# A change to a kernel

A Trainium2 kernel in raw Bass for eight cores. Each change is traced through the code before it is run; then its result is given, and at the end why.

## The inputs

From the reference program:

~~~python
kernel_name = 'mk_cond_resid_d1_seqx_r2_9ccacd'
_drawn_inputs = setup_inputs
def setup_inputs(seed: int=0):
    np.random.seed(seed)
    _w = jnp.asarray
    def _rec_inputs():
        import jax
        import jax.numpy as jnp
        _rk = jax.random.key(seed)
        x = -0.000125 + 0.9999 * jax.random.normal(jax.random.fold_in(_rk, 1), (4, 1024, 512), jnp.float32)
        _lenS = 1024 - jax.random.randint(jax.random.fold_in(_rk, 7), (4,), 0, max(1, 1024 // 4) + 1, jnp.int32)
        _lenS2 = 1024 - jax.random.randint(jax.random.fold_in(_rk, 8), (4,), 0, max(1, 1024 // 4) + 1, jnp.int32)
        cond_1024 = 0.00782532 + 1.00527 * jax.random.normal(jax.random.fold_in(_rk, 11), (4, 512), jnp.float32)
        return (x, cond_1024)
    x, cond_1024 = _rec_inputs()
    def _L0_cond_setup():
        import jax, jax.numpy as jnp
        import numpy as np
        NHID = 512
        NHEAD = 16
        HEAD_DIM = 64
        B, L = (8, 2048)
        key = jax.random.key(seed)
        ks = jax.random.split(key, 12)
        s_in = 1.0 / np.sqrt(NHID)
        s_o = 1.0 / np.sqrt(NHEAD * HEAD_DIM)
        return {'x': jax.random.normal(ks[0], (B, L, NHID), dtype=jnp.float32), 'ax': jax.random.normal(ks[1], (B, NHID), dtype=jnp.float32), 'WQ_w': jax.random.normal(ks[2], (NHID, NHEAD * HEAD_DIM), dtype=jnp.float32) * s_in, 'WQ_b': jnp.zeros((NHEAD * HEAD_DIM,), dtype=jnp.float32), 'WK_w': jax.random.normal(ks[3], (NHID, NHEAD * HEAD_DIM), dtype=jnp.float32) * s_in, 'WK_b': jnp.zeros((NHEAD * HEAD_DIM,), dtype=jnp.float32), 'WV_w': jax.random.normal(ks[4], (NHID, NHEAD * HEAD_DIM), dtype=jnp.float32) * s_in, 'WV_b': jnp.zeros((NHEAD * HEAD_DIM,), dtype=jnp.float32), 'WO_w': jax.random.normal(ks[5], (NHEAD * HEAD_DIM, NHID), dtype=jnp.float32) * s_o, 'WO_b': jnp.zeros((NHID,), dtype=jnp.float32)}
    _L0_cond_all = _L0_cond_setup()
    _L0_cond_in = {k: v for k, v in _L0_cond_all.items() if k in ('WQ_w', 'WQ_b', 'WK_w', 'WK_b', 'WV_w', 'WV_b', 'WO_w', 'WO_b')}
    del _L0_cond_all
    return {'x': x, 'cond_1024': cond_1024, 'L0_cond_WQ_w': _L0_cond_in['WQ_w'], 'L0_cond_WQ_b': _L0_cond_in['WQ_b'], 'L0_cond_WK_w': _L0_cond_in['WK_w'], 'L0_cond_WK_b': _L0_cond_in['WK_b'], 'L0_cond_WV_w': _L0_cond_in['WV_w'], 'L0_cond_WV_b': _L0_cond_in['WV_b'], 'L0_cond_WO_w': _L0_cond_in['WO_w'], 'L0_cond_WO_b': _L0_cond_in['WO_b']}
def setup_inputs(seed=0):
    import zlib
    import numpy as np
    out = dict(_drawn_inputs(seed))
    spreads = {'L0_cond_WQ_b': (0.0, 0.1),
     'L0_cond_WK_b': (0.0, 0.1),
     'L0_cond_WV_b': (0.0, 0.301),
     'L0_cond_WO_b': (0.0, 0.1)}
    factors = {}
    for name, (base, spread) in spreads.items():
        noise = np.random.default_rng([zlib.crc32(name.encode()), seed]).standard_normal(out[name].shape)
        drawn = base * np.exp(spread * noise) if base else spread * noise
        out[name] = jnp.asarray(drawn.astype(out[name].dtype))
    for name, factor in factors.items():
        out[name] = (out[name] * factor).astype(out[name].dtype)
    return out
~~~

## The kernel

This version passes the check below.

~~~python
from contextlib import ExitStack
from itertools import islice
import concourse.bass as bass
from concourse import mybir
F32 = mybir.dt.float32
F32R = mybir.dt.float32r
ALU = mybir.AluOpType
AX = mybir.AxisListType
ACT = mybir.ActivationFunctionType
P = 128
CORES = 8
BATCHES = 4
TOK = 512
HALF = TOK // 2
C = 512
KC = C // P
HEADS = 16
HD = 64
CH = HEADS * HD
NC = CH // P
LANES = P // HEADS
STRIP = 32
GROUPS = P // STRIP
GT = HALF // GROUPS
BANK = 512
TAPS = 3
XCOLS = HALF + 2
XPAD = 264
SCALE = HD ** -0.5
RING = 8
S_SLOTS = 4
V_SLOTS = 4
PAIRS = 3
VALS = 4
TILES = TOK // P
X_PIECES = (KC, 1)
X_DONE = (0, X_PIECES[0])
WARM = 10
WARM_BETWEEN = 2
ITEMS = [(w, c) for c in range(NC) for w in "kq"] + [("v", c) for c in range(NC)]
ITEMS += [("o", c) for c in range(NC)] + [("x", t) for t in range(TILES)]
ORDER = {item: n for n, item in enumerate(ITEMS)}
SPLIT = [i for i in ITEMS if i[0] in "kqo"]
DVE_LOW = [("k", 0), ("q", 0)]
POOL_LOW = [i for i in SPLIT if i not in DVE_LOW]
LAST_COLS = (slice(0, C // 2), slice(C // 2, C))
LAST_CS = (NC - 2, NC - 1)
SUMMED = 7
FIRST_COLLECTS = 1 + NC - SUMMED
POOL_COND = [4, 5, 6, 7]
DVE_COND = [c for c in range(NC) if c not in POOL_COND]
DVE_SUMS = [(1, 0), (1, NC - 1)]
def build(nc, xT, wts, cond_rows, bo_rows, biases_in, tables_in, out):
    with ExitStack() as ctx:
        def sb(name, shape, dt=F32):
            return ctx.enter_context(nc.sbuf_tensor(name, shape, dt))
        def ps(name, shape):
            return ctx.enter_context(nc.psum_tensor(name, shape, F32))
        def sem(name):
            return ctx.enter_context(nc.semaphore(name))
        w_hi = {w: sb(f"w{w}_hi", [P, NC, C], F32R) for w in "kqo"}
        w_lo = {w: sb(f"w{w}_lo", [P, NC, C], F32R) for w in "kqo"}
        raw = sb("raw", [P, RING, C])
        x_raw = sb("x_raw", [P, 2, KC, XPAD])
        x_hi, x_lo = sb("x_hi", [P, 2, KC, XCOLS], F32R), sb("x_lo", [P, 2, KC, XCOLS], F32R)
        keys = sb("keys", [P, NC, TOK + 2])
        first_score_term = sb("first_score_term", [P, TAPS + 1, HALF])
        score_terms_apart = sb("score_terms_apart", [P, S_SLOTS - 2, TAPS, HALF])
        score_term = [first_score_term[:], score_terms_apart[:, 0], score_terms_apart[:, 1],
                      x_raw[:, 0].rearrange("p k n -> p (k n)")[:, 0:TAPS * HALF].rearrange("p (j n) -> p j n", j=TAPS)]
        value_terms_apart = sb("value_terms_apart", [P, V_SLOTS - 1, TAPS, HALF])
        value_term = [value_terms_apart[:, n] for n in range(V_SLOTS - 1)]
        value_term.append(x_raw[:, 1].rearrange("p k n -> p (k n)")[:, 0:TAPS * HALF].rearrange("p (j n) -> p j n", j=TAPS))
        peak = sb("peak", [P, GT])
        expd = sb("expd", [P, TAPS + 1, GT])
        norm = sb("norm", [P, GT])
        whole_alpha = sb("whole_alpha", [P, TAPS, GT])
        group_alpha = sb("group_alpha", [P, TAPS, GT], F32R)
        pair_value = sb("pair_value", [P, PAIRS, HALF])
        value = sb("value", [P, VALS, HALF])
        att0_hi, att0_lo = sb("att0_hi", [P, NC, HALF], F32R), sb("att0_lo", [P, NC, HALF], F32R)
        att_hi = [att0_hi[:], w_hi["k"].rearrange("p c n -> p (c n)")[:, 0:NC * HALF].rearrange("p (c n) -> p c n", c=NC)]
        att_lo = [att0_lo[:], w_lo["k"].rearrange("p c n -> p (c n)")[:, 0:NC * HALF].rearrange("p (c n) -> p c n", c=NC)]
        cond = sb("cond", [P, C])
        biases = sb("biases", [P, 3, NC])
        bq, bk, bv = (biases[:, n, :] for n in range(3))
        tables = sb("tables", [P, STRIP + 1 + P + GROUPS])
        collect = tables[:, 0:STRIP + 1]
        low_rows = collect[:, STRIP:STRIP + 1]
        strip_spread = tables[:, STRIP + 1:STRIP + 1 + P]
        in_strip = tables[:, STRIP + 1 + P:STRIP + 1 + P + GROUPS]
        spread = sb("spread", [P, GROUPS, P], F32R)
        neg_bk = sb("neg_bk", [P, NC])
        neg_cond_key = sb("neg_cond_key", [P, NC])
        cond_key = sb("cond_key", [P, NC])
        cond_value = sb("cond_value", [P, NC])
        cond_value_biased = sb("cond_value_biased", [P, NC])
        key_to_value = sb("key_to_value", [P, NC])
        warm = att0_lo[:, 0, 0:P]
        warm_exp = value[:, 0, 0:1]
        ps_k = [ps(f"ps_k{n}", [P, C]) for n in range(2)]
        ps_q = [ps(f"ps_q{n}", [P, C]) for n in range(2)]
        ps_s = ps("ps_s", [P, 2 * C])
        ps_o0 = [ps(f"ps_o{n}", [P, C]) for n in range(2)]
        ps_o = [ps_o0[0], ps_q[0], ps_k[0], ps_k[1]]
        last_out = ps_q[1][:, LAST_COLS[0]]
        logits = [ps_o0[h][:, 0:(TAPS + 1) * GT].rearrange("p (j n) -> p j n", j=TAPS + 1) for h in range(2)]
        inverse = [ps_o0[h][:, (TAPS + 1) * GT:(TAPS + 2) * GT] for h in range(2)]
        high_alpha = [ps_o0[h][:, (TAPS + 2) * GT:(2 * TAPS + 2) * GT].rearrange("p (j n) -> p j n", j=TAPS)
                      for h in range(2)]
        cond_row = ps_o0[1][:]
        alpha = ps_s[:, 0:TAPS * HALF].rearrange("p (j n) -> p j n", j=TAPS)
        score_sum = alpha
        raw_in = [sem(f"raw_in{s}") for s in range(RING)]
        x_in = [[sem(f"x_in{h}{n}") for n in range(2)] for h in range(2)]
        small_in = sem("small_in")
        cond_in = sem("cond_in")
        tables_in_sb = sem("tables_in_sb")
        spread_ready = sem("spread_ready")
        stored = sem("stored")
        warm_set = sem("warm_set")
        w_hi_ready = sem("w_hi_ready")
        w_low_dve = sem("w_low_dve")
        w_low_pool = sem("w_low_pool")
        x_hi_ready = sem("x_hi_ready")
        x_low_ready = sem("x_low_ready")
        second_x_low_ready = sem("second_x_low_ready")
        neg_bk_ready = sem("neg_bk_ready")
        neg_cond_ready = sem("neg_cond_ready")
        k_done = sem("k_done")
        q_done = sem("q_done")
        k_ready = sem("k_ready")
        cond_row_ready = sem("cond_row_ready")
        score_term_ready = sem("score_term_ready")
        score_sum_ready = sem("score_sum_ready")
        scores_collected = sem("scores_collected")
        value_term_ready = sem("value_term_ready")
        pair_ready = sem("pair_ready")
        pool_value_ready = sem("pool_value_ready")
        alpha_ready = sem("alpha_ready")
        dve_step = sem("dve_step")
        shifted_ready = sem("shifted_ready")
        exp_ready = sem("exp_ready")
        group_alpha_ready = sem("group_alpha_ready")
        own_value_ready = sem("own_value_ready")
        cond_value_ready = sem("cond_value_ready")
        key_to_value_ready = sem("key_to_value_ready")
        pool_step = sem("pool_step")
        wv_used = sem("wv_used")
        cond_product_ready = sem("cond_product_ready")
        cond_summed = sem("cond_summed")
        att_hi_ready = sem("att_hi_ready")
        att_ready = sem("att_ready")
        resid_ready = sem("resid_ready")
        o_done = sem("o_done")
        out_ready = sem("out_ready")
        block = ctx.enter_context(nc.Block())
        HALVES = [(h, c) for h in range(2) for c in range(NC)]
        SEQ = {hc: n for n, hc in enumerate(HALVES)}
        POOL_SUMS = [hc for hc in HALVES if hc not in DVE_SUMS]
        def value_summed(h, c):
            if (h, c) in DVE_SUMS:
                return own_value_ready, DVE_SUMS.index((h, c)) + 1
            return pool_value_ready, POOL_SUMS.index((h, c)) + 1
        def low_done(item):
            if item in POOL_LOW:
                return w_low_pool, POOL_LOW.index(item) + 1
            return w_low_dve, DVE_LOW.index(item) + 1
        def cond_value_done(c):
            if c in POOL_COND:
                return cond_summed, POOL_COND.index(c) + 1
            return wv_used, DVE_COND.index(c) + 1
        def raw_slot(item):
            n = ORDER[item]
            return raw[:, n % RING, :]
        def raw_arrived(item):
            n = ORDER[item]
            return raw_in[n % RING], 16 * (n // RING + 1)
        def window(c, h):
            first = keys[:, c, h * HALF:(h + 1) * HALF]
            return bass.AP(first.tensor, first.offset, [list(first.ap[0]), [1, TAPS], [1, HALF]])
        def x_piece(h, n):
            return slice(n * KC // X_PIECES[h], (n + 1) * KC // X_PIECES[h])
        def each_tap(row, taps=TAPS):
            return row.unsqueeze(1).to_broadcast([P, taps, row.shape[-1]])
        def group(g):
            return slice(g * GT, (g + 1) * GT)
        @block.sync
        def _(sp):
            def load(item):
                n = ORDER[item]
                if n >= RING:
                    before = ITEMS[n - RING]
                    if before[0] == "v":
                        sp.wait_ge(*cond_value_done(before[1]))
                    else:
                        sp.wait_ge(*low_done(before))
                sp.dma_start(raw_slot(item), wts[item[0]][item[1]]).then_inc(raw_in[n % RING], 16)
            def load_x(h, n):
                k = slice(n * KC // 2, (n + 1) * KC // 2)
                sp.dma_start(x_raw[:, h, k, :], xT[h, n]).then_inc(x_in[h][n], 16)
            load(("k", 0))
            load_x(0, 0)
            load(("q", 0))
            load_x(0, 1)
            sp.wait_ge(x_in[0][0], 16)
            sp.dma_start(biases[:], biases_in).then_inc(small_in, 16)
            for item in ITEMS[2:]:
                load(item)
                if item == ("q", NC - 1):
                    load_x(1, 0)
                    load_x(1, 1)
                if item == ("q", 3):
                    sp.dma_start(tables[:], tables_in).then_inc(tables_in_sb, 16)
                if item == ("q", NC - 2):
                    sp.dma_start(cond[:], cond_rows).then_inc(cond_in, 16)
            for t in range(TILES - 1):
                sp.wait_ge(out_ready, t + 1)
                sp.dma_start(out[t], raw_slot(("x", t))).then_inc(stored, 16)
            for n, cols in enumerate(LAST_COLS):
                sp.wait_ge(out_ready, TILES + n)
                sp.dma_start(out[TILES - 1][:, cols], raw_slot(("x", TILES - 1))[:, cols]).then_inc(stored, 16)
            sp.wait_ge(stored, 16 * (TILES - 1 + len(LAST_COLS)))
        @block.tensor
        def _(pe):
            def three_passes(dst, stat, mov, before=(), ks=range(KC)):
                for a, b in ((0, 0), (0, 1), (1, 0)):
                    for k in ks:
                        for wait in before:
                            if wait[0] == (a, b, k):
                                pe.wait_ge(*wait[1:])
                        mm = pe.matmul(dst, stat[a](k), mov[b](k), start=(a, b, k) == (0, 0, 0),
                                       stop=(a, b, k) == (1, 0, KC - 1))
                return mm
            def warm_up(count):
                for _ in range(count):
                    pe.matmul(ps_o[0][:], warm, warm.unsqueeze(1).to_broadcast([P, C // P, P]), start=True, stop=True)
            def weights(w, c):
                return [lambda k, part=part: part[w][:, c, k * P:(k + 1) * P] for part in (w_hi, w_lo)]
            def tokens(h, cols):
                return [lambda k, part=part: part[:, h, k, cols] for part in (x_hi, x_lo)]
            X_WAITS = [((0, b, k), ready, k + 1) for b, ready in enumerate((x_hi_ready, x_low_ready)) for k in range(KC)]
            def keys_of(h, c, ks=range(KC)):
                n = SEQ[h, c]
                before = []
                if h == 0 and ks[0] == 0:
                    pe.wait_ge(w_hi_ready, SPLIT.index(("k", c)) + 1)
                    before.append(((1, 0, 0), *low_done(("k", c))))
                if n == 0:
                    before += X_WAITS
                if (h, c) == (1, 0):
                    before.append(((0, 1, 0), second_x_low_ready, 1))
                if n >= 2:
                    pe.wait_ge(k_ready, n - 1)
                cols = slice(0, XCOLS) if h == 0 else slice(1, HALF + 1)
                dst = ps_k[n % 2][:, 0:XCOLS if h == 0 else HALF]
                mm = three_passes(dst, weights("k", c), tokens(h, cols), before, ks)
                if ks[-1] == KC - 1:
                    mm.then_inc(k_done, 1)
            def queries_of(h, c, ks=range(KC)):
                n = SEQ[h, c]
                before = []
                if h == 0 and ks[0] == 0:
                    pe.wait_ge(w_hi_ready, SPLIT.index(("q", c)) + 1)
                    before.append(((1, 0, 0), *low_done(("q", c))))
                if n >= 2:
                    pe.wait_ge(score_term_ready, n - 1)
                cols = slice(1, HALF + 1) if h == 0 else slice(0, HALF)
                mm = three_passes(ps_q[n % 2][:, 0:HALF], weights("q", c), tokens(h, cols), before, ks)
                if ks[-1] == KC - 1:
                    mm.then_inc(q_done, 1)
            def collect_scores(h, c):
                n = SEQ[h, c]
                first = c == 0
                if h == 0 and c < SUMMED:
                    pe.wait_ge(tables_in_sb, 16)
                    pe.wait_ge(score_sum_ready, SUMMED - 1)
                    src, first = score_term[0], True
                else:
                    if h == 1 and c == 0:
                        pe.wait_ge(wv_used, len(DVE_COND))
                    pe.wait_ge(score_term_ready, n + 1)
                    src = score_term[n % S_SLOTS]
                taps = TAPS + 1 if first else TAPS
                for g in range(GROUPS):
                    mm = pe.matmul(logits[h][g * STRIP:(g + 1) * STRIP, 0:taps], collect[:, 0:STRIP], src[:, 0:taps, group(g)],
                                   start=first, stop=c == NC - 1)
                mm.then_inc(scores_collected, 1)
            def spread_weights(h):
                if h == 0:
                    pe.wait_ge(spread_ready, GROUPS)
                else:
                    pe.wait_ge(value_term_ready, NC)
                pe.wait_ge(group_alpha_ready, h + 1)
                for g in range(GROUPS):
                    pe.matmul(alpha[:, 0:2, group(g)], spread[:, g, :], group_alpha[:, 0:2, :], start=True, stop=True)
                for g in range(GROUPS):
                    mm = pe.matmul(alpha[:, 2, group(g)], spread[:, g, :], group_alpha[:, 2, :], start=True, stop=True)
                mm.then_inc(alpha_ready, 1)
            def last_rows_of(c, n):
                pe.wait_ge(att_ready, SEQ[1, c] + 1)
                dst = (ps_o[TILES - 1][:, LAST_COLS[0]], last_out)[n]
                hi, lo = (part[1][:, c, P:2 * P] for part in (att_hi, att_lo))
                wo_high, wo_low = (part["o"][:, c, LAST_COLS[n]] for part in (w_hi, w_lo))
                pe.matmul(dst, hi, wo_high, start=n == 1 and c == LAST_CS[0], stop=False)
                pe.matmul(dst, hi, wo_low, start=False, stop=False)
                mm = pe.matmul(dst, lo, wo_high, start=False, stop=c == NC - 1)
                if c == NC - 1:
                    mm.then_inc(o_done, 1)
            def output_of(h, c, t):
                pe.wait_ge(att_hi_ready, SEQ[h, c] + 1)
                if h == 0 and t == 0:
                    pe.wait_ge(w_hi_ready, SPLIT.index(("o", c)) + 1)
                    pe.wait_ge(*low_done(("o", c)))
                dst = ps_o[2 * h + t][:]
                hi, lo = (part[h][:, c, t * P:(t + 1) * P] for part in (att_hi, att_lo))
                pe.matmul(dst, hi, w_hi["o"][:, c, :], start=c == 0, stop=False)
                pe.matmul(dst, hi, w_lo["o"][:, c, :], start=False, stop=False)
                if t == 0:
                    pe.wait_ge(att_ready, SEQ[h, c] + 1)
                mm = pe.matmul(dst, lo, w_hi["o"][:, c, :], start=False, stop=c == NC - 1)
                if c == NC - 1:
                    mm.then_inc(o_done, 1)
            pe.wait_ge(warm_set, 1)
            warm_up(WARM)
            first, second = range(KC // 2), range(KC // 2, KC)
            keys_of(0, 0, first)
            warm_up(WARM_BETWEEN)
            queries_of(0, 0, first)
            keys_of(0, 0, second)
            queries_of(0, 0, second)
            for c in range(1, NC):
                keys_of(0, c)
                queries_of(0, c)
            pe.wait_ge(x_hi_ready, sum(X_PIECES))
            for c in range(NC):
                keys_of(1, c)
                if c == 0:
                    for cc in range(SUMMED - 1, NC):
                        collect_scores(0, cc)
                if c == 4:
                    for cc in range(4):
                        collect_scores(1, cc)
                if c == 7:
                    for cc in range(4, 7):
                        collect_scores(1, cc)
                if c == 2:
                    spread_weights(0)
                queries_of(1, c)
            for c in range(NC - 1):
                output_of(0, c, 0)
                if c == 1:
                    collect_scores(1, NC - 1)
            pe.wait_ge(score_term_ready, 2 * NC)
            output_of(0, 0, 1)
            output_of(0, 1, 1)
            spread_weights(1)
            output_of(0, NC - 1, 0)
            for c in range(2, NC - 2):
                output_of(0, c, 1)
            pe.wait_ge(k_ready, 2 * NC)
            fill = {1: NC - 2, 3: NC - 1}
            for c in range(NC - 2):
                output_of(1, c, 0)
                output_of(1, c, 1)
                if c in fill:
                    output_of(0, fill[c], 1)
            for c in LAST_CS:
                output_of(1, c, 0)
            for n in range(len(LAST_COLS)):
                for c in LAST_CS:
                    last_rows_of(c, n)
        @block.scalar
        def _(act):
            def weight_high(item):
                w, c = item
                act.wait_ge(*raw_arrived(item))
                act.activation(w_hi[w][:, c, :], raw_slot(item), ACT.Copy).then_inc(w_hi_ready, 1)
            def x_high(h, n):
                k = x_piece(h, n)
                for part in range(2):
                    if k.start <= part * KC // 2 < k.stop:
                        act.wait_ge(x_in[h][part], 16)
                act.activation(x_hi[:, h, k, :], x_raw[:, h, k, 0:XCOLS], ACT.Copy).then_inc(x_hi_ready, 1)
            def keys_out(h, c):
                n = SEQ[h, c]
                act.wait_ge(k_done, n + 1)
                if h == 0:
                    act.activation(neg_cond_key[:, c:c + 1], ps_k[n % 2][:, 0:1], ACT.Copy,
                                   scale=-1.0).then_inc(neg_cond_ready, 1)
                    if c == 0:
                        act.wait_ge(neg_bk_ready, 1)
                    act.activation(keys[:, c, 0:1], ps_k[n % 2][:, 0:1], ACT.Identity, scale=-1.0,
                                   bias=neg_bk[:, c:c + 1])
                    act.wait_ge(neg_cond_ready, c + 1)
                    src, dst = ps_k[n % 2][:, 1:XCOLS], keys[:, c, 1:XCOLS]
                else:
                    src, dst = ps_k[n % 2][:, 0:HALF], keys[:, c, XCOLS:XCOLS + HALF]
                act.activation(dst, src, ACT.Identity, bias=neg_cond_key[:, c:c + 1]).then_inc(k_ready, 1)
            def cond_sum(c):
                act.wait_ge(cond_product_ready, POOL_COND.index(c) + 1)
                act.activation(raw_slot(("v", c)), raw_slot(("v", c)), ACT.Copy,
                               accum_out=cond_value[:, c:c + 1]).then_inc(cond_summed, 1)
            def exp_of(h):
                act.wait_ge(shifted_ready, h + 1)
                act.activation(expd[:], expd[:], ACT.Exp, scale=-SCALE).then_inc(exp_ready, 1)
            def value_high(h, c):
                act.wait_ge(*value_summed(h, c))
                if h == 0 and c == 0:
                    act.wait_ge(cond_value_ready, 1)
                act.activation(att_hi[h][:, c, :], value[:, SEQ[h, c] % VALS, :], ACT.Identity,
                               bias=cond_value_biased[:, c:c + 1]).then_inc(att_hi_ready, 1)
            act.wait_ge(warm_set, 2)
            act.activation(warm_exp, warm_exp, ACT.Exp)
            weight_high(("k", 0))
            ahead = iter(SPLIT[1:])
            x_high(0, 0)
            x_high(0, 1)
            weight_high(next(ahead))
            x_high(0, 2)
            x_high(0, 3)
            for _ in range(2):
                weight_high(next(ahead))
            for c in range(NC):
                keys_out(0, c)
                if c < NC - 2:
                    for _ in range(2):
                        weight_high(next(ahead))
                if c == 4:
                    act.wait_ge(cond_in, 16)
                    act.activation(cond_row, cond[:], ACT.Copy).then_inc(cond_row_ready, 1)
                if c == 5:
                    x_high(1, 0)
            act.wait_ge(tables_in_sb, 16)
            for g in range(GROUPS):
                act.activation(spread[:, g, :], strip_spread, ACT.Copy, scale=in_strip[:, g:g + 1]).then_inc(spread_ready, 1)
            exp_of(0)
            for c in range(NC):
                keys_out(1, c)
                if c == 0:
                    for cc in POOL_COND:
                        cond_sum(cc)
                if c >= 3:
                    value_high(0, c - 3)
                for item in islice(ahead, 2 if c == 0 else 1):
                    weight_high(item)
            value_high(0, 5)
            value_high(0, 6)
            exp_of(1)
            value_high(0, 7)
            for c in range(NC):
                value_high(1, c)
        @block.vector
        def _(dve):
            steps = [0]
            def step(ins):
                steps[0] += 1
                ins.then_inc(dve_step, 1)
                return steps[0]
            def weight_low(item):
                w, c = item
                dve.wait_ge(w_hi_ready, SPLIT.index(item) + 1)
                dve.tensor_tensor(w_lo[w][:, c, :], raw_slot(item), w_hi[w][:, c, :].bitcast(F32),
                                  ALU.subtract).then_inc(w_low_dve, 1)
            def x_low(n):
                k = x_piece(0, n)
                dve.wait_ge(x_hi_ready, n + 1)
                dve.tensor_tensor(x_lo[:, 0, k, :], x_raw[:, 0, k, 0:XCOLS], x_hi[:, 0, k, :].bitcast(F32),
                                  ALU.subtract).then_inc(x_low_ready, 1)
            def score_terms(h, c):
                n = SEQ[h, c]
                dst = score_sum if n == 0 else score_term[n % S_SLOTS][:, 0:TAPS]
                if h == 0 and c >= S_SLOTS + 1:
                    dve.wait_ge(score_sum_ready, c - S_SLOTS)
                if h == 1:
                    dve.wait_ge(scores_collected, FIRST_COLLECTS + max(c - S_SLOTS + 1, 0))
                dve.wait_ge(q_done, n + 1)
                dve.wait_ge(k_ready, n + 1)
                if n == 0:
                    dve.wait_ge(small_in, 16)
                dve.scalar_tensor_tensor(dst, each_tap(ps_q[n % 2][:, 0:HALF]),
                                         bq[:, c:c + 1], window(c, h), ALU.add, ALU.mult).then_inc(score_term_ready, 1)
            def sum_scores(c):
                dve.wait_ge(score_term_ready, c + 1)
                if c > 1:
                    dve.wait_ge(score_sum_ready, c - 1)
                dst = score_term[0][:, 0:TAPS] if c == SUMMED - 1 else score_sum
                dve.tensor_tensor(dst, score_sum, score_term[c % S_SLOTS][:, 0:TAPS],
                                  ALU.add).then_inc(score_sum_ready, 1)
            def value_terms(h, c):
                if c == 0:
                    dve.wait_ge(alpha_ready, h + 1)
                    dve.wait_ge(key_to_value_ready, 1)
                n = SEQ[h, c]
                if n >= V_SLOTS:
                    dve.wait_ge(*value_summed(*HALVES[n - V_SLOTS]))
                dve.scalar_tensor_tensor(value_term[n % V_SLOTS], window(c, h), key_to_value[:, c:c + 1], alpha,
                                         ALU.add, ALU.mult).then_inc(value_term_ready, 1)
            def own_value(h, c):
                dve.wait_ge(value_term_ready, SEQ[h, c] + 1)
                if SEQ[h, c] >= VALS:
                    dve.wait_ge(att_ready, SEQ[h, c] - VALS + 1)
                dve.tensor_reduce(value[:, SEQ[h, c] % VALS, :], value_term[SEQ[h, c] % V_SLOTS].rearrange("p j n -> p n j"), AX.X,
                                  ALU.add).then_inc(own_value_ready, 1)
            def value_low(h, c):
                dve.wait_ge(att_hi_ready, SEQ[h, c] + 1)
                dve.scalar_tensor_tensor(att_lo[h][:, c, :], value[:, SEQ[h, c] % VALS, :],
                                         cond_value_biased[:, c:c + 1], att_hi[h][:, c, :].bitcast(F32),
                                         ALU.add, ALU.subtract).then_inc(att_ready, 1)
            def cond_value_of(c):
                if c == 0:
                    dve.wait_ge(cond_row_ready, 1)
                dve.wait_ge(*raw_arrived(("v", c)))
                dve.scalar_tensor_tensor(raw_slot(("v", c)), raw_slot(("v", c)), 1.0, cond_row, ALU.mult, ALU.mult,
                                         accum_out=cond_value[:, c:c + 1]).then_inc(wv_used, 1)
            def logits_shifted(h):
                dve.wait_ge(scores_collected, FIRST_COLLECTS + h * NC)
                n = step(dve.tensor_reduce(peak[:], logits[h].rearrange("p j n -> p n j"), AX.X, ALU.max))
                dve.wait_ge(dve_step, n)
                dve.scalar_tensor_tensor(expd[:], each_tap(peak[:], TAPS + 1), 0.0, logits[h], ALU.max,
                                         ALU.subtract).then_inc(shifted_ready, 1)
            def softmax_weights(h):
                dve.wait_ge(exp_ready, h + 1)
                n = step(dve.tensor_reduce(norm[:], expd.rearrange("p j n -> p n j"), AX.X, ALU.add))
                dve.wait_ge(dve_step, n)
                n = step(dve.reciprocal(inverse[h], norm[:]))
                dve.wait_ge(dve_step, n)
                dve.tensor_tensor(high_alpha[h].bitcast(F32R), expd[:, 0:TAPS, :], each_tap(inverse[h]), ALU.mult)
                n = step(dve.tensor_tensor(whole_alpha[:], expd[:, 0:TAPS, :], each_tap(inverse[h]), ALU.mult))
                dve.wait_ge(dve_step, n)
                dve.scalar_tensor_tensor(group_alpha[:], whole_alpha[:], low_rows, high_alpha[h], ALU.mult,
                                         ALU.subtract).then_inc(group_alpha_ready, 1)
            def add_residual(t, cols=slice(0, C)):
                dve.wait_ge(o_done, t + 1)
                dve.wait_ge(resid_ready, 16)
                rows = raw_slot(("x", t))[:, cols]
                return dve.tensor_tensor(rows, ps_o[t][:, cols], rows, ALU.add)
            def add_last_columns():
                dve.wait_ge(o_done, TILES + 1)
                rows = raw_slot(("x", TILES - 1))[:, LAST_COLS[1]]
                return dve.tensor_tensor(rows, last_out, rows, ALU.add)
            dve.memset(warm.bitcast(F32), 0.0).then_inc(warm_set, 1)
            dve.memset(warm_exp, 0.0).then_inc(warm_set, 1)
            dve.memset(first_score_term[:, TAPS, :], 0.0).then_inc(warm_set, 1)
            lows = iter(DVE_LOW)
            x_low(0)
            x_low(1)
            for _ in DVE_LOW:
                weight_low(next(lows))
            x_low(2)
            x_low(3)
            dve.wait_ge(small_in, 16)
            dve.tensor_scalar(neg_bk[:], bk, -1.0, None, ALU.mult).then_inc(neg_bk_ready, 1)
            for c in range(NC):
                score_terms(0, c)
                if 1 <= c < SUMMED:
                    sum_scores(c)
                if c in (5, 6):
                    cond_value_of(c - 5)
            cond_value_of(2)
            logits_shifted(0)
            cond_value_of(3)
            softmax_weights(0)
            score_terms(1, 0)
            score_terms(1, 1)
            value_terms(0, 0)
            score_terms(1, 2)
            value_terms(0, 1)
            score_terms(1, 3)
            value_low(0, 0)
            value_terms(0, 2)
            value_low(0, 1)
            value_terms(0, 3)
            for c in range(4, 7):
                score_terms(1, c)
                value_terms(0, c)
                value_low(0, c - 2)
            value_terms(0, 7)
            score_terms(1, 7)
            value_low(0, 5)
            logits_shifted(1)
            value_low(0, 6)
            softmax_weights(1)
            value_low(0, 7)
            value_terms(1, 0)
            value_terms(1, 1)
            own_value(1, 0)
            value_terms(1, 2)
            for c in range(3, NC):
                value_low(1, c - 3)
                value_terms(1, c)
            own_value(1, NC - 1)
            for c in range(NC - 3, NC):
                value_low(1, c)
            for t in range(TILES - 1):
                add_residual(t).then_inc(out_ready, 1)
            add_residual(TILES - 1, LAST_COLS[0]).then_inc(out_ready, 1)
            n = step(add_residual(TILES - 1, LAST_COLS[1]))
            dve.wait_ge(dve_step, n)
            add_last_columns().then_inc(out_ready, 1)
        @block.gpsimd
        def _(pool):
            def weight_low(item):
                w, c = item
                pool.wait_ge(w_hi_ready, SPLIT.index(item) + 1)
                pool.tensor_tensor(w_lo[w][:, c, :], raw_slot(item), w_hi[w][:, c, :].bitcast(F32),
                                   ALU.subtract).then_inc(w_low_pool, 1)
            def second_x_low():
                pool.wait_ge(x_hi_ready, sum(X_PIECES))
                pool.tensor_tensor(x_lo[:, 1], x_raw[:, 1, :, 0:XCOLS], x_hi[:, 1].bitcast(F32),
                                   ALU.subtract).then_inc(second_x_low_ready, 1)
            def cond_product(c):
                pool.wait_ge(*raw_arrived(("v", c)))
                pool.wait_ge(cond_in, 16)
                pool.tensor_tensor(raw_slot(("v", c)), raw_slot(("v", c)), cond[:], ALU.mult).then_inc(cond_product_ready, 1)
            def cond_keys_less_bias():
                pool.wait_ge(small_in, 16)
                pool.wait_ge(neg_cond_ready, NC)
                pool.tensor_tensor(cond_key[:], bk, neg_cond_key[:], ALU.subtract).then_inc(pool_step, 1)
                pool.wait_ge(pool_step, 1)
                pool.tensor_tensor(cond_key[:], cond_key[:], bv, ALU.subtract).then_inc(pool_step, 1)
            def cond_differences():
                pool.wait_ge(wv_used, len(DVE_COND))
                pool.wait_ge(cond_summed, len(POOL_COND))
                pool.wait_ge(pool_step, 2)
                pool.tensor_tensor(key_to_value[:], cond_key[:], cond_value[:], ALU.subtract).then_inc(key_to_value_ready, 1)
                pool.tensor_tensor(cond_value_biased[:], cond_value[:], bv, ALU.add).then_inc(cond_value_ready, 1)
            def pair_taps(h, c):
                n = POOL_SUMS.index((h, c))
                pool.wait_ge(value_term_ready, SEQ[h, c] + 1)
                own = value_term[SEQ[h, c] % V_SLOTS]
                pool.tensor_tensor(pair_value[:, n % PAIRS, :], own[:, 0, :], own[:, 1, :], ALU.add).then_inc(pair_ready, 1)
            def add_value(h, c):
                n, seq = POOL_SUMS.index((h, c)), SEQ[h, c]
                if seq >= VALS:
                    pool.wait_ge(att_ready, seq - VALS + 1)
                pool.wait_ge(pair_ready, n + 1)
                pool.tensor_tensor(value[:, seq % VALS, :], pair_value[:, n % PAIRS, :], value_term[seq % V_SLOTS][:, 2, :],
                                   ALU.add).then_inc(pool_value_ready, 1)
            def add_bias():
                for t in range(TILES):
                    pool.wait_ge(*raw_arrived(("x", t)))
                first = ORDER["x", 0] % RING
                pool.dma_start(raw[:, first:first + TILES, :], bo_rows.unsqueeze(1).to_broadcast([P, TILES, C]),
                               accum_op=ALU.add).then_inc(resid_ready, 16)
            lows = iter(POOL_LOW)
            for _ in range(len(POOL_LOW) - NC):
                weight_low(next(lows))
            second_x_low()
            for c in POOL_COND:
                cond_product(c)
            cond_keys_less_bias()
            cond_differences()
            for c in range(3):
                weight_low(next(lows))
            for h, c in POOL_SUMS:
                pair_taps(h, c)
                add_value(h, c)
                for item in lows:
                    weight_low(item)
                    break
                if (h, c) == (0, NC - 1):
                    add_bias()
def kernel(**inputs):
    import numpy as np
    import concourse.bacc as bacc
    from concourse import mybir as mb
    from concourse.bass_utils import run_bass_kernel_spmd as run
    x = np.asarray(inputs["x"])
    cond = np.asarray(inputs["cond_1024"])
    def by_lane(w):
        return w.reshape(*w.shape[:-1], HEADS, NC, LANES)
    def projection(name):
        w = by_lane(np.asarray(inputs[name]).reshape(KC, P, CH))
        return w.transpose(3, 1, 0, 2, 4).reshape(NC, P, C)
    def by_channel(w):
        return w.reshape(HEADS, NC, LANES, C).transpose(1, 0, 2, 3).reshape(NC, P, C)
    biases = [by_lane(np.asarray(inputs[f"L0_cond_W{w}_b"])).transpose(0, 2, 1).reshape(P, NC) for w in "QKV"]
    to_head = np.kron(np.eye(HEADS), np.ones((LANES, 1))).astype(np.float32)
    common = {
        "wk": projection("L0_cond_WK_w"),
        "wq": projection("L0_cond_WQ_w"),
        "wo": by_channel(np.asarray(inputs["L0_cond_WO_w"])),
        "wv": by_channel(np.asarray(inputs["L0_cond_WV_w"]).T),
        "bo": np.broadcast_to(np.asarray(inputs["L0_cond_WO_b"]), (P, C)),
        "biases": np.stack(biases, axis=1),
        "tables": np.concatenate([to_head, to_head, np.arange(P)[:, None] // HEADS % 2,
                                  np.tile(np.concatenate([-to_head.T, to_head.T]), (GROUPS, 1)),
                                  np.kron(np.eye(GROUPS), np.ones((STRIP, 1)))], axis=1).astype(np.float32),
    }
    in_maps = []
    for core in range(CORES):
        b, odd = divmod(core, CORES // BATCHES)
        row = x[b][::-1] if odd else x[b]
        row = row[:TOK + 1]
        halves = [np.concatenate([cond[b][None], row[:HALF + 1]]), np.concatenate([row[HALF:], row[TOK:]])]
        own = {
            "xT": np.stack([np.pad(part.T.reshape(2, KC // 2, P, XCOLS).transpose(0, 2, 1, 3), [(0, 0)] * 3 + [(0, XPAD - XCOLS)])
                            for part in halves]),
            "x": row[:TOK].reshape(TILES, P, C),
            "cond": np.broadcast_to(cond[b], (P, C)),
        }
        in_maps.append({"in_" + k: np.ascontiguousarray(v) for k, v in {**common, **own}.items()})
    nc = bacc.Bacc("TRN2", target_bir_lowering=False, num_devices=1)
    ap = {k[3:]: nc.dram_tensor(k, v.shape, mb.dt.from_np(v.dtype), kind="ExternalInput").ap()
          for k, v in in_maps[0].items()}
    out = nc.dram_tensor("out", (TILES, P, C), mb.dt.float32, kind="ExternalOutput").ap()
    wide = {"k": ap["wk"], "q": ap["wq"], "o": ap["wo"], "v": ap["wv"], "x": ap["x"]}
    build(nc, ap["xT"], wide, ap["cond"], ap["bo"], ap["biases"], ap["tables"], out)
    got = run(nc, in_maps, core_ids=list(range(CORES)))
    rows = [got.results[core]["out"].reshape(TOK, C) for core in range(CORES)]
    parts = [r[::-1] if core % 2 else r for core, r in enumerate(rows)]
    return np.concatenate(parts).reshape(x.shape)
~~~

## The check

Each version is built for the chip and then run in the instruction-level simulator with its race detector on. The run must end, and the outputs must be finite and agree with the reference within bounds. A version can fail by a data race, a semaphore race, a deadlock, NaN or inf, wrong values, a read of memory that it has not written, or a refusal by the build. The simulator fills memory that was never written with NaN and refuses most reads of bytes that still belong to an earlier tile. The race detector takes semaphore waits and drains, with what follows from them, as order. Queue order serves between TensorE's matmuls and transposes, except in the row-tile case below; on another engine it does not order a compute instruction's write after an earlier compute instruction's read, whatever the distance. It also counts as data races, when nothing orders them, two engines on one PSUM bank and 32-partition quadrant, reads included; two matmuls from different row tiles of one tiling mode into one bank and quadrant; and two Pool instructions in which different Q7 cores both read or both write the same 16 partitions, the cores being counted from each operand's start partition. A wait on an engine's compute instruction covers its earlier compute instructions. Most reads of SBUF or PSUM bytes last written under another tensor's name are refused, padding included.

## Change 1, to the kernel above

~~~diff
--- before.py
+++ after.py
@@ -47,6 +47,8 @@
 LAST_CS = (NC - 2, NC - 1)
 SUMMED = 7
 FIRST_COLLECTS = 1 + NC - SUMMED
+SECOND_SUMMED = 3
+SECOND_COLLECTS = 1 + NC - SECOND_SUMMED
 POOL_COND = [4, 5, 6, 7]
 DVE_COND = [c for c in range(NC) if c not in POOL_COND]
 DVE_SUMS = [(1, 0), (1, NC - 1)]
@@ -101,16 +103,17 @@
         ps_k = [ps(f"ps_k{n}", [P, C]) for n in range(2)]
         ps_q = [ps(f"ps_q{n}", [P, C]) for n in range(2)]
         ps_s = ps("ps_s", [P, 2 * C])
-        ps_o0 = [ps(f"ps_o{n}", [P, C]) for n in range(2)]
+        ps_o01 = ps("ps_o01", [P, 2 * C])
+        ps_o0 = [ps_o01[:, 0:C], ps_o01[:, C:2 * C]]
         ps_o = [ps_o0[0], ps_q[0], ps_k[0], ps_k[1]]
         last_out = ps_q[1][:, LAST_COLS[0]]
         logits = [ps_o0[h][:, 0:(TAPS + 1) * GT].rearrange("p (j n) -> p j n", j=TAPS + 1) for h in range(2)]
         inverse = [ps_o0[h][:, (TAPS + 1) * GT:(TAPS + 2) * GT] for h in range(2)]
         high_alpha = [ps_o0[h][:, (TAPS + 2) * GT:(2 * TAPS + 2) * GT].rearrange("p (j n) -> p j n", j=TAPS)
                       for h in range(2)]
-        cond_row = ps_o0[1][:]
+        cond_row = ps_o0[1]
         alpha = ps_s[:, 0:TAPS * HALF].rearrange("p (j n) -> p j n", j=TAPS)
-        score_sum = alpha
+        score_sum = [bank[:, 0:TAPS * HALF].rearrange("p (j n) -> p j n", j=TAPS) for bank in (ps_s, ps_o01)]
         raw_in = [sem(f"raw_in{s}") for s in range(RING)]
         x_in = [[sem(f"x_in{h}{n}") for n in range(2)] for h in range(2)]
         small_in = sem("small_in")
@@ -170,6 +173,10 @@
             if c in POOL_COND:
                 return cond_summed, POOL_COND.index(c) + 1
             return wv_used, DVE_COND.index(c) + 1
+        def summed(h):
+            return (SUMMED, SECOND_SUMMED)[h]
+        def collected(h, c):
+            return h * FIRST_COLLECTS + max(c - summed(h) + 2, 0)
         def raw_slot(item):
             n = ORDER[item]
             return raw[:, n % RING, :]
@@ -271,14 +278,12 @@
                     mm.then_inc(q_done, 1)
             def collect_scores(h, c):
                 n = SEQ[h, c]
-                first = c == 0
-                if h == 0 and c < SUMMED:
+                first = c == summed(h) - 1
+                if first:
                     pe.wait_ge(tables_in_sb, 16)
-                    pe.wait_ge(score_sum_ready, SUMMED - 1)
-                    src, first = score_term[0], True
+                    pe.wait_ge(score_sum_ready, SUMMED - 1 + h * (SECOND_SUMMED - 1))
+                    src = score_term[0]
                 else:
-                    if h == 1 and c == 0:
-                        pe.wait_ge(wv_used, len(DVE_COND))
                     pe.wait_ge(score_term_ready, n + 1)
                     src = score_term[n % S_SLOTS]
                 taps = TAPS + 1 if first else TAPS
@@ -339,10 +344,9 @@
                     for cc in range(SUMMED - 1, NC):
                         collect_scores(0, cc)
                 if c == 4:
-                    for cc in range(4):
-                        collect_scores(1, cc)
+                    collect_scores(1, SECOND_SUMMED - 1)
                 if c == 7:
-                    for cc in range(4, 7):
+                    for cc in range(SECOND_SUMMED, NC - 1):
                         collect_scores(1, cc)
                 if c == 2:
                     spread_weights(0)
@@ -469,23 +473,26 @@
                                   ALU.subtract).then_inc(x_low_ready, 1)
             def score_terms(h, c):
                 n = SEQ[h, c]
-                dst = score_sum if n == 0 else score_term[n % S_SLOTS][:, 0:TAPS]
+                dst = score_sum[h] if c == 0 else score_term[n % S_SLOTS][:, 0:TAPS]
                 if h == 0 and c >= S_SLOTS + 1:
                     dve.wait_ge(score_sum_ready, c - S_SLOTS)
+                if h == 1 and c == 0:
+                    dve.wait_ge(group_alpha_ready, 1)
                 if h == 1:
-                    dve.wait_ge(scores_collected, FIRST_COLLECTS + max(c - S_SLOTS + 1, 0))
+                    dve.wait_ge(score_sum_ready, SUMMED - 1 + min(max(c - S_SLOTS, 0), SECOND_SUMMED - 1))
+                    dve.wait_ge(scores_collected, collected(h, c - S_SLOTS) if c > S_SLOTS else FIRST_COLLECTS + (c == S_SLOTS))
                 dve.wait_ge(q_done, n + 1)
                 dve.wait_ge(k_ready, n + 1)
                 if n == 0:
                     dve.wait_ge(small_in, 16)
                 dve.scalar_tensor_tensor(dst, each_tap(ps_q[n % 2][:, 0:HALF]),
                                          bq[:, c:c + 1], window(c, h), ALU.add, ALU.mult).then_inc(score_term_ready, 1)
-            def sum_scores(c):
-                dve.wait_ge(score_term_ready, c + 1)
+            def sum_scores(h, c):
+                dve.wait_ge(score_term_ready, SEQ[h, c] + 1)
                 if c > 1:
-                    dve.wait_ge(score_sum_ready, c - 1)
-                dst = score_term[0][:, 0:TAPS] if c == SUMMED - 1 else score_sum
-                dve.tensor_tensor(dst, score_sum, score_term[c % S_SLOTS][:, 0:TAPS],
+                    dve.wait_ge(score_sum_ready, h * (SUMMED - 1) + c - 1)
+                dst = score_term[0][:, 0:TAPS] if c == summed(h) - 1 else score_sum[h]
+                dve.tensor_tensor(dst, score_sum[h], score_term[c % S_SLOTS][:, 0:TAPS],
                                   ALU.add).then_inc(score_sum_ready, 1)
             def value_terms(h, c):
                 if c == 0:
@@ -514,7 +521,7 @@
                 dve.scalar_tensor_tensor(raw_slot(("v", c)), raw_slot(("v", c)), 1.0, cond_row, ALU.mult, ALU.mult,
                                          accum_out=cond_value[:, c:c + 1]).then_inc(wv_used, 1)
             def logits_shifted(h):
-                dve.wait_ge(scores_collected, FIRST_COLLECTS + h * NC)
+                dve.wait_ge(scores_collected, FIRST_COLLECTS + h * SECOND_COLLECTS)
                 n = step(dve.tensor_reduce(peak[:], logits[h].rearrange("p j n -> p n j"), AX.X, ALU.max))
                 dve.wait_ge(dve_step, n)
                 dve.scalar_tensor_tensor(expd[:], each_tap(peak[:], TAPS + 1), 0.0, logits[h], ALU.max,
@@ -554,7 +561,7 @@
             for c in range(NC):
                 score_terms(0, c)
                 if 1 <= c < SUMMED:
-                    sum_scores(c)
+                    sum_scores(0, c)
                 if c in (5, 6):
                     cond_value_of(c - 5)
             cond_value_of(2)
@@ -563,8 +570,10 @@
             softmax_weights(0)
             score_terms(1, 0)
             score_terms(1, 1)
+            sum_scores(1, 1)
             value_terms(0, 0)
             score_terms(1, 2)
+            sum_scores(1, 2)
             value_terms(0, 1)
             score_terms(1, 3)
             value_low(0, 0)
~~~

### Trace

**1. Hunks in order.**
- Constants: `SECOND_SUMMED = 3`, `SECOND_COLLECTS = 1 + 8 - 3 = 6`. `FIRST_COLLECTS` stays 2.
- PSUM: `ps_o0`, `ps_o1` become `ps_o01` [128, 1024] with two 512-column views. `cond_row` is now a view, and `score_sum` becomes a pair: columns 0:768 of `ps_s` and of `ps_o01`.
- Helpers `summed` and `collected`.
- `collect_scores`: `first` is c = 6 (h=0) or c = 2 (h=1); the `wv_used` wait goes.
- PE loop: (1,2) is collected at c=4, and 3..6 at c=7.
- `score_terms`: destination and waits for h=1, plus a `group_alpha_ready` wait.
- `sum_scores(h, c)`: counts and destination per half.
- `logits_shifted`: waits for 2 + 6h.
- DVE order: `sum_scores(1, 1)` and `sum_scores(1, 2)` are added.

**2. Banks and shapes.** PSUM holds `ps_k` 2, `ps_q` 2, `ps_s` 2 and `ps_o01` 2 banks: 8 in all, as before. `ps_o01` follows whole banks, so its columns 0:512 and 512:1024 are one bank each (call them O0, O1). `logits[0]` is O0 columns 0:256, `inverse[0]` 256:320, `high_alpha[0]` 320:512. `logits[1]` is O1 0:256. Matmul outputs lie in O0 or in O1, never across. `ps_o[0][:]`, `ps_o[t][:, cols]` and the rearranges now index an access pattern, which takes slices just as `raw_slot(...)[:, cols]` does. `score_sum[1]` covers all of O0 and O1 columns 0:256, so it overlaps the logits of both halves, the softmax scratch of half 0 and `cond_row`.

**3. Does `score_terms(1, 0)` overwrite something still in use?** It writes `score_sum[1]`. Earlier O0 accesses: PE warm-up and collects (0,6), (0,7); DVE reads of `logits[0]`; the write and the reads of `inverse[0]`, the write of `high_alpha[0]`; and the read of `high_alpha[0]` by the `group_alpha` instruction. The new `dve.wait_ge(group_alpha_ready, 1)` waits for that last DVE instruction and covers the earlier ones. The PE side is closed by `scores_collected` ≥ 2. O1: ACT wrote `cond_row`, and DVE waited on `cond_row_ready`; the last reader is `cond_value_of(3)`, issued before `softmax_weights(0)`, hence covered too. Closed.

**4. Bank conflict with PE while DVE sums in O0 and O1?** DVE touches both banks in `score_terms(1,0)`, `sum_scores(1,1)` and `sum_scores(1,2)`. The next PE write to O1 is collect (1,2), behind `pe.wait_ge(score_sum_ready, 6 + 2)`. The eighth increment is `sum_scores(1,2)`: half 0 gives six (c=1..6), half 1 two. The next PE write to O0 is `output_of(0, 0, 0)`, later in PE program order than that wait. `spread_weights(0)` at c=2 writes `ps_s` only, which half 1's sum does not use, and its `group_alpha_ready` wait covers the last read of `score_sum[0]`. ACT's only access to these banks was `cond_row`. Closed.

**5. Removed wait `wv_used`.** It protected `cond_row` in O1 from the first half-1 collect. `score_sum_ready` ≥ 8 is a completion of a DVE instruction later than all four `cond_value_of` calls, so it covers them.

**6. Sum arithmetic.** Half 1: c=0 goes to `score_sum[1]`, c=1 (n=9) to slot 1, c=2 (n=10) to slot 2. `sum_scores(1,1)` waits `score_term_ready` 10, which covers both inputs, and writes in place. `sum_scores(1,2)` waits 11 and `score_sum_ready` 7, reads `score_sum[1]` and slot 2, writes slot 0 taps 0..2. Slot indices `c % 4` and `(8+c) % 4` agree. Each add has one PSUM input and one SBUF input; the Trainium skill's PSUM page allows a VectorE instruction one PSUM tensor input. `score_terms` also has one (`ps_q`). The PSUM outputs are fp32, 4-byte.

**7. Slot reuse for half 1.** Waits by c, as (`score_sum_ready`, `scores_collected`):
- c=0..3: (6, 2). Slot 1 was last read by `sum_scores(0,5)`, slot 2 by `sum_scores(0,6)`, slot 3 by collect (0,7). All covered.
- `sum_scores(1,2)` into slot 0: last reader collect (0,6), count 1, already passed by DVE.
- c=4: (6, 3), slot 0, read by collect (1,2), which is count 3.
- c=5: (7, `collected(1,1)` = 2), slot 1, read by `sum_scores(1,1)`, count 7.
- c=6: (8, 3), slot 2, read by `sum_scores(1,2)`, count 8.
- c=7: (8, `collected(1,3)` = 4), slot 3, read by collect (1,3), count 4.

Every reader is closed.

**8. Collect counts and the accumulation group.** Counts: (0,6)=1, (0,7)=2, (1,2)=3, (1,3)=4, (1,4)=5, (1,5)=6, (1,6)=7, (1,7)=8. `logits_shifted(1)` waits 2 + 6 = 8: exact. For h=1 the first collect has `start` true with taps = 4, source `first_score_term`, whose row 3 is the zero memset; each group g writes its own quadrant, so one group's clear does not touch another's bits. The start overwrites the DVE sum left in O1 columns 0:256. Later collects add to 0:192 and tap 3 stays zero. `stop` remains at c=7. Terms 0,1,2 enter through the sum, 3..7 one by one: none lost or doubled. For h=0, c=7 gives `first` false and source slot 3, as required.

**9. Deadlock?** PE at c=4 waits for `sum_scores(1,2)`. That needs `score_terms(1,2)`: `queries_of(1,2)` was issued at PE c=2, and it waits only for `score_term_ready` 9. DVE places `value_terms(0,0)` before it, needing `alpha_ready` 1: `spread_weights(0)` is issued before `queries_of(1,2)` and waits for `group_alpha_ready` 1, which DVE reaches before `score_terms(1,0)`. `key_to_value_ready` needs ACT's `cond_sum` after `keys_out(1,0)` and DVE's four `wv_used`, none behind PE c=4. Next, `score_terms(1,4)` waits for count 3, given at PE c=4; `queries_of(1,6)` waits for `score_term_ready` 13, which is that term. At PE c=7 the collects need up to `score_terms(1,6)` (15), whose queries precede. The DVE steps before it need `att_hi_ready` up to 4, given by ACT once `keys_out(1,6)` is through. `score_terms(1,7)` needs count 4, collected before `queries_of(1,7)`. In between, `value_low(0,4)` needs `att_hi_ready` 5, after `keys_out(1,7)`, whose keys matmuls precede the c=7 collects. No cycle.

**10. The end of half 1.** `softmax_weights(1)` uses O1 for `inverse[1]` and `high_alpha[1]` after all eight collects. PE writes only O0, `ps_q`, `ps_k` and `ps_s` from then on, as `ps_o` does not contain `ps_o0[1]`. The `alpha` writes of `spread_weights(1)` wait `value_term_ready` 8 and are independent of `score_sum[1]`. Each semaphore still has a single incrementing engine. The fp32 sums change only rounding order.

**11. Weighing.** No fault was met. The riskiest new access is the write of `score_sum[1]` across O0 and O1, over softmax scratch and `cond_row`, with PE's logits to follow. It is closed by `dve.wait_ge(group_alpha_ready, 1)` before it and `pe.wait_ge(score_sum_ready, 8)` after it. The forecast is that the version passes.

Verdict before the run: it passes the check (chance of passing: 94 in 100).

### Result

The version passed the check. It also gave the right result on a Trainium2 chip.

## Why change 1 passed

A near version failed with a data race:

~~~text
RaceCondition: Single-core race (core 0)
WRITE(ps_o01) without proper synchronization with prior op READ(ps_o01) which is DVE instruction #35, but this WRITE is only synchronized with DVE instructions through #34.
[cut]
~~~

From that version to this one:

~~~diff
--- before.py
+++ after.py
@@ -477,4 +477,6 @@
                 if h == 0 and c >= S_SLOTS + 1:
                     dve.wait_ge(score_sum_ready, c - S_SLOTS)
+                if h == 1 and c == 0:
+                    dve.wait_ge(group_alpha_ready, 1)
                 if h == 1:
                     dve.wait_ge(score_sum_ready, SUMMED - 1 + min(max(c - S_SLOTS, 0), SECOND_SUMMED - 1))
~~~

The weakest place is the write of `score_sum[1]` by `score_terms(1, 0)`. It covers columns 0:768 of `ps_o01`, so it lies over `high_alpha[0]` (columns 320:512). The last DVE instruction before it, which makes `group_alpha`, reads that scratch.

The waits `score_sum_ready` ≥ 6 and `scores_collected` ≥ 2 say nothing about that read. The task's checker rule decides: outside TensorE, queue order does not order a compute instruction's write after an earlier compute instruction's read, whatever the distance. The line that supplies the order is `dve.wait_ge(group_alpha_ready, 1)`. A wait on an engine's compute instruction covers its earlier compute instructions, so it also covers the reads of `logits[0]`, `inverse[0]` and `cond_row`.

The near version differs only by lacking that wait. Its message names a read of `ps_o01` by DVE #35, with order only through #34. Counting DVE compute instructions from one, #34 is the `whole_alpha` product, which `dve_step` already covers, and #35 is the `group_alpha` instruction. The printed part of the message does not name the writer, but the code leaves only `score_terms(1, 0)`: it is the first write of `ps_o01` after #35, and every later write of it waits for a count that covers #35.

Against PE, `pe.wait_ge(score_sum_ready, ...)` at 8 holds collect (1,2) until the DVE sums are done. The slot waits and the final collect count of 8 also recount correctly.

The trace in hindsight. The forecast was right. Step 3 decided it: it found the overlap with `high_alpha[0]` and closed it with the `group_alpha_ready` wait, which is the line whose absence the near run reports. Steps 4 and 5 close the PE side of both banks and the removed `wv_used` wait; steps 7 and 8 close slot reuse and the collect counts. 

The simulator pass settles the cycle question of step 9 and the value question of steps 6 and 8 for this check. The separate chip run gave the right result with the wait in place. The near version on a chip is not run.

To carry over. When a running sum is moved into PSUM columns that also hold softmax scratch, find the last same-engine read of every overlapped column and check that a semaphore wait covers that very instruction before the first new write.
